# A change to a kernel

A Trainium2 kernel in raw Bass. Each change is traced through the code before it is run; then its result is given, and at the end why.

## The inputs

From the reference program:

~~~python
kernel_name = 'mk_seq_postln_d2_jaxref_r8_c25c16'
~~~

The reference program's inputs, by name, type and shape:

~~~text
L0_attn_x: float32 [8, 256, 128]
L0_attn_Wqkv: float32 [128, 384]
L0_attn_bqkv: float32 [384]
L0_attn_Wproj: float32 [128, 128]
L0_attn_bproj: float32 [128]
L0_ffn_W_exp: float32 [128, 512]
L0_ffn_b_exp: float32 [512]
L0_ffn_up_weights: float32 [9, 256, 2, 2]
L0_ffn_up_bias: float32 [512]
L0_ffn_down_weights: float32 [9, 256, 2, 2]
L0_ffn_W_con: float32 [512, 128]
L0_ffn_b_con: float32 [128]
L0_ffn_down_bias: float32 [128]
L1_attn_Wqa: float32 [128, 64]
L1_attn_Wqb: float32 [64, 128]
L1_attn_Wkva: float32 [128, 32]
L1_attn_Wkvb: float32 [32, 64]
L1_attn_Wout: float32 [128, 128]
L1_attn_bout: float32 [128]
L1_ffn_w_gate: int32 [384, 128]
L1_ffn_w_up: int32 [384, 128]
L1_ffn_w_down: int32 [128, 384]
~~~

## The kernel

This version passes the check below. Parts that the changes do not touch are left out, as marked.

~~~python
import numpy as np
import concourse.bass as bass
from concourse import mybir
from contextlib import ExitStack
NB = 8
T = 256
W = 128
P = 128
H = 16
D = W // H
TOK = NB * T
NT = TOK // P
QT = T // P
HU = 512
HC = HU // P
LOW = 7
HS = 384
SC = HS // P
DEQUANT = float(np.float32(1.0 / 127.0))
QLORA, KVLORA, KVH = 64, 32, 4
FT = 512
NF = TOK // FT
FS = FT // P
EPS = 1e-5
SCALE = float(D) ** -0.5
MASKED = -1e30
BATCHES = 2 * NB
HEADS = BATCHES * H
# ... lines 29 to 65 stand in the diff
    return n if rest == 0 and 0 <= n < NF else None
def block_kernel(nc, x_nat, x_t, ones, wqk0, wv0, bqk0, bv0, wproj, bproj, u0, d0, fac_u, fac_d, bfw, bup, bcon, bdown,
# ... lines 68 to 73 left out
    with ctx:
        def sb(name, shape, dt=F32):
            return ctx.enter_context(nc.sbuf_tensor(name, shape, dt))
        def sem(name):
            return ctx.enter_context(nc.semaphore(name))
# ... lines 79 to 88 left out
        down = sb("down", [P, HC, W])
# ... lines 90 to 95 left out
        bhid = sb("bhid", [P, HC])
        bcon_sb = sb("bcon_sb", [P, W])
        bdown_sb = sb("bdown_sb", [P, W])
        wup = sb("wup", [P, HU])
# ... lines 100 to 114 left out
        xt = sb("xt", [P, TOK])
        xb = sb("xb", [P, NT, W])
        qk = sb("qk", [P, 2, 2, T])
        ry = sb("ry", [P, 2, T])
        rs = sb("rs", [P, 2, T])
        QK = sb("QK", [P, QK_RING, GROUPS, 2, T])
        V = sb("V", [P, V_RING, 4, VPAD])
# ... lines 122 to 124 left out
        E = sb("E", [P, E_RING, 4, 2 * T])
        O = sb("O", [P, 2, 2, T])
        rec = sb("rec", [P, 4 * QT * 2, 2])
        at = sb("at", [P, QT, W])
        att = sb("att", [P, T])
        NA, N0, N1 = [{"r": sb(f"r_{k}", [P, n, W]), "stats": sb(f"stats_{k}", [P, n, 6]), "mv": sb(f"mv_{k}", [P, n, 2]),
                       "ve": sb(f"ve_{k}", [P, n]), "nm": sb(f"nm_{k}", [P, n]), "rstd": sb(f"rstd_{k}", [P, n]),
                       "ln": sb(f"ln_{k}", [P, 2, n, W])}
                      for k, n in (("a", QT), ("f", FS), ("g", QT))]
        hid0 = sb("hid0", [P, HC, FT])
        hid1 = sb("hid1", [P, 2, SC, T])
        th = sb("th", [P, 2, T])
        gated = sb("gated", [P, 2, T])
        SM = [ctx.enter_context(nc.psum_tensor(f"SM{i}", [P, 512], F32)) for i in range(S_RING)]
        ST = [ctx.enter_context(nc.psum_tensor(f"ST{i}", [P, 512], F32)) for i in range(S_RING)]
        G = [ctx.enter_context(nc.psum_tensor(f"G{i}", [P, 512], F32)) for i in range(2)]
        ld = {n: sem(f"ld_{n}") for n in ("x0", "x", "qk", "v", "id", "bf", "up", "bv", "bvc", "xb", "proj", "l1", "next", "rope", "gate")}
        zeros_ready, v_clean, half_ready = sem("zeros_ready"), sem("v_clean"), sem("half_ready")
        bv_ready, bproj_ready, xb0_ready, bnext_ready = sem("bv_ready"), sem("bproj_ready"), sem("xb0_ready"), sem("bnext_ready")
        bv_ps = sem("bv_ps")
        path_ready = [sem(f"path_ready{i}") for i in range(2)]
        mid_ready = sem("mid_ready")
        bx_ps, bx_out, bd_ps, bd_out = sem("bx_ps"), sem("bx_out"), sem("bd_ps"), sem("bd_out")
        up_ready, wup_ps, wup_ready, bhid_ready = sem("up_ready"), sem("wup_ps"), sem("wup_ready"), sem("bhid_ready")
        wl1_ps, wl1_ready, wf_ready = sem("wl1_ps"), sem("wl1_ready"), sem("wf_ready")
        pool_chain, dve_chain, act_chain = sem("pool_chain"), sem("dve_chain"), sem("act_chain")
        A = {n: sem(f"a_{n}") for n in (
            "qk_ps", "qk_out", "y_out", "rotated", "v_ps", "v_ready", "sm_ps", "max_done", "mt_ps", "mt_ready",
# ... lines 153 to 159 stand in the diff
        ones_in = [sem(f"ones_in{i}") for i in range(QK_RING)]
        m_in = [sem(f"m_in{i}") for i in range(4)]
        swapped = [sem(f"swapped{i}") for i in range(2)]
        stored = [sem(f"stored{i}") for i in range(2)]
        g_bank = {}
# ... lines 165 to 167 left out
        def layer(b):
            return b // NB
# ... lines 170 to 173 left out
        def _(sp):
# ... lines 175 to 178 left out
            late = [(ld["bv"], wproj_sb[:, :], wproj), (ld["bv"], bproj_sb[:, :], over_partitions(bproj)),
# ... lines 180 to 183 left out
            late += [(ld["next"], dst[:, :], over_partitions(src))
                     for dst, src in ((bcon_sb, bcon), (bdown_sb, bdown), (bout_sb, bout))]
            late += [(ld["next"], wout_sb[:, :], wout)]
            late += [(ld["l1"], dst[:, :], src)
# ... lines 188 to 224 stand in the diff
        def _(pe):
            claims = []
            def claim(task, semaphore, value):
                if len(claims) >= 2:
                    pe.wait_ge(*claims[-2])
                bank = G[len(claims) % 2]
                claims.append((semaphore, value))
                g_bank[task] = bank
# ... lines 233 to 239 stand in the diff
                        pe.wait_ge(A["max_done"], m - S_RING + 1)
                rows = slice(STRIP * j, STRIP * j + MAXROW)
                q = QK[rows, b % QK_RING, r, 0, c * P:(c + 1) * P]
                if layer(b) == 0:
                    cols, keys = slice(c * T, (c + 1) * T), slice(0, T)
# ... lines 245 to 251 stand in the diff
                if c == 0:
                    if m % 8 == 0:
                        n = m // 8
                        pe.wait_ge(m_in[n % 4], 16 * (n // 4 + 1))
                    if m % H == 0 and b < QK_RING:
                        pe.wait_ge(ones_in[b], 16)
                    if m >= S_RING:
                        pe.wait_ge(A["exp_done"], m - S_RING + 1)
                rows = slice(STRIP * j, STRIP * (j + 1))
                q0 = c * P if layer(b) == 1 else 0
                ins = nc.tensor.matmul(ST[m % S_RING][:, c * T:(c + 1) * T - q0], QK[rows, b % QK_RING, r, 1, c * P:(c + 1) * P],
# ... lines 263 to 306 stand in the diff
                        pe.wait_ge(ld["id"], 16)
                    pe.wait_ge(A["max_done"], 8 * (n + 1))
                    for q in range(QT):
                        ins = nc.tensor.transpose(bank[0:8, q * P:(q + 1) * P], mx[:, n % 2, q, :], id32[:, :])
                    ins.then_inc(A["mt_ps"], 1)
                if (b := batch_at(g, AT_T)) is not None:
                    bank = claim(("t", b), A["at_ready"], b + 1)
                    pe.wait_ge(A["o_ready"], 2 * (b + 1))
# ... lines 315 to 340 left out
                        ins = nc.tensor.transpose(bank[:, q * P:(q + 1) * P], NA["ln"][:, b % 2, q, :], id32[:, :])
                    ins.then_inc(A["xt_ps"], 1)
                if (b := batch_at(g, AT_QK)) is not None:
# ... lines 344 to 351 left out
                    else:
                        bank = claim(("qk", b), A["y_out"], b - NB + 1)
                        if b % 2 == 0:
                            pe.wait_ge(F0["xt_ready"], (b - NB) // 2 + 1)
                        if b == NB:
                            pe.wait_ge(wl1_ready, 1)
                    w = wqk_sb if layer(b) == 0 else wl1
# ... lines 359 to 365 stand in the diff
                    x0 = (b % NB) * T
                    for k in range(QT):
# ... lines 368 to 386 stand in the diff
                    for s in range(FS):
# ... lines 388 to 409 stand in the diff
                    bank = claim("bv", bproj_ready, 1)
                    pe.wait_ge(bv_ready, 1)
                    pe.wait_ge(ld["bv"], 32)
                    nc.tensor.matmul(bank[:, 0:W], bv_all[:, :], wproj_sb[:, :], start=True, stop=True).then_inc(bv_ps, 1)
                if g == JOIN:
                    bank = claim("join", wl1_ready, 1)
# ... lines 416 to 441 left out
        def _(act):
            act.dma_start(wqk_sb[:, :, :], wqk0).then_inc(ld["qk"], 16)
            act.dma_start(bqk_sb[:, :], bqk0).then_inc(ld["qk"], 16)
# ... lines 445 to 476 stand in the diff
                        act.wait_ge(m_in[(n - 2) % 4], 16 * ((n - 2) // 4 + 1))
                    act.activation(mt[:, n % 2, :], g_bank["mt", n][0:8, 0:T], ACT.Copy).then_inc(A["mt_ready"], 1)
                if (b := batch_at(g, AT_ATT)) is not None:
# ... lines 480 to 482 left out
                    act.activation(att[:, :], g_bank["att", b][:, 0:T], ACT.Copy).then_inc(A["att_ready"], 1)
# ... lines 484 to 487 left out
                if (b := batch_at(g, AT_QK)) is not None:
                    act.wait_ge(A["qk_ps"], b + 1)
                    if layer(b) == 0:
                        if b >= 2:
                            act.wait_ge(qk_in[(b - 2) % QK_RING], 16 * STRIPS * ((b - 2) // QK_RING + 1))
                        else:
                            act.wait_ge(ld["qk"], 32)
                        for s in range(2):
                            act.activation(qk[:, b % 2, s, :], g_bank["qk", b][:, s * T:(s + 1) * T], ACT.Identity,
                                           bias=bqk_sb[:, s:s + 1]).then_inc(A["qk_out"], 1)
                    else:
                        if b > NB:
# ... lines 500 to 506 stand in the diff
                    elif b == 0:
                        act.wait_ge(v_clean, 3)
# ... lines 509 to 524 stand in the diff
                        .then_inc(wl1_ready, 1)
                for i in range(2):
                    if g == BXU[i]:
                        act.wait_ge(bx_ps, i + 1)
                        act.activation(up[0][:, 2 * i:2 * i + 2, :],
                                       g_bank["bxu", i][:, 0:2 * (W + 1)].rearrange("p (c w) -> p c w", c=2), ACT.Copy).then_inc(bx_out, 1)
# ... lines 531 to 533 left out
                if g == TURN:
                    act.wait_ge(wup_ps, 1)
                    act.activation(wup[:, :], g_bank["turn"][:, :], ACT.Copy).then_inc(wup_ready, 1)
        @block.vector
        def _(dve):
            links = [0]
            def link(ins):
# ... lines 541 to 551 stand in the diff
            dve.wait_ge(v_clean, 1)
            for e in range(2):
                for x in range(2):
                    ones = V[:, :, 2 * x + e, :][:, :, 16 - 7 * e:16 - 7 * e + 8 * VCOL - 15]
                    ins = nc.vector.memset(ones[:, :, 0:8 * VCOL - 15:VCOL], 1.0)
                ins.then_inc(v_clean, 1)
# ... lines 558 to 565 stand in the diff
                    dve.wait_ge(A["sm_ps"], m + 1)
                    if m % 8 == 0 and n >= 2:
                        dve.wait_ge(A["mt_ps"], n - 1)
                    bank = SM[m % S_RING]
                    if layer(b) == 0:
                        ins = nc.vector.tensor_reduce(mx[:, n % 2, :, i], bank[:, :].rearrange("p (q k) -> p q k", q=QT),
                                                      AX.X, ALU.max, negate=True)
                    else:
                        if m == NB * H:
                            dve.wait_ge(ld["rope"], 48)
                        if m >= NB * H + 2:
                            dve.wait_ge(A["max_done"], m - 1)
                        for q, lo, hi in ((1, 0, T), (0, T, T + P)):
                            ins = nc.vector.tensor_tensor_reduce(
# ... lines 580 to 585 stand in the diff
                    link(nc.vector.reciprocal(rec[:, :, :], found[:, :, 2 * D:2 * D + 2]))
                    if b:
                        dve.wait_ge(A["att_ps"], b)
                    nc.vector.tensor_tensor(at[:, :, :].rearrange("p q (x e d) -> p (q x) e d", e=2, d=D),
                                            found[:, :, 0:2 * D].rearrange("p x (e d) -> p x e d", d=D),
                                            rec[:, :, :].unsqueeze(3).broadcast_to([P, 16, 2, D]), ALU.mult).then_inc(A["at_ready"], 1)
                if (b := batch_at(g, AT_PROJ)) is not None:
# ... lines 593 to 595 left out
                    if layer(b) == 1 and b % 2 == 0:
                        dve.wait_ge(F0["xb_ready"], (b - NB) // 2 + 1)
                    if b:
                        dve.wait_ge(A["ln_ready"], b)
                    x0 = QT * (b % NB)
# ... lines 601 to 638 stand in the diff
        @block.gpsimd
        def _(pool):
            links = [0]
            def link(ins):
                links[0] += 1
                ins.then_inc(pool_chain, 1)
                pool.wait_ge(pool_chain, links[0])
            def normalise(N, n, parity, ln_ready):
                nc.gpsimd.tensor_scalar(N["nm"][:, :], N["mv"][:, :, 0], -1.0, 0.0, ALU.mult, ALU.add)
                link(nc.gpsimd.tensor_scalar(N["ve"][:, :], N["mv"][:, :, 1], 1.0, EPS, ALU.mult, ALU.add))
                link(nc.gpsimd.tensor_tensor(N["rstd"][:, :], N["ve"][:, :], half[:, 0:n], ALU.pow))
                for s in range(n):
                    ins = nc.gpsimd.tensor_scalar(N["ln"][:, parity, s, :], N["r"][:, s, :], N["nm"][:, s:s + 1],
                                                  N["rstd"][:, s:s + 1], ALU.add, ALU.mult)
                ins.then_inc(ln_ready, 1)
            def paths(i):
                for s in range(1, LOW):
# ... lines 656 to 658 left out
                    src = (facs if s == 1 else path)[i][:, :, old]
                    pattern = "p c (b l) -> p c b l" if i == 0 else "p c (l b) -> p c l b"
                    wide = src.unsqueeze(2 + i).broadcast_to([P, HC, 2, n] if i == 0 else [P, HC, n, 2])
                    ins = nc.gpsimd.tensor_tensor(path[i][:, :, new].rearrange(pattern, b=2), wide,
# ... lines 663 to 666 left out
            def mix(src, dst, c, stage, n, done):
# ... lines 668 to 671 left out
                pairs = (slice(0, HC, 2), slice(1, HC, 2)) if stage == 0 else (slice(0, 2), slice(2, HC))
                for here, there in (pairs, pairs[::-1]):
                    ins = nc.gpsimd.tensor_tensor(other[:, here, 0:n], src[:, there], weight(1, here), ALU.mult)
                link(ins)
                ins = nc.gpsimd.tensor_tensor(dst, own[:, :, 0:n], other[:, :, 0:n], ALU.add)
                ins.then_inc(done, 1)
# ... lines 678 to 697 stand in the diff
                if (b := batch_at(g, AT_LN)) is not None:
                    if b == 0:
                        pool.wait_ge(half_ready, 1)
                    pool.wait_ge(A["var_ready"], b + 1)
                    if b >= 2:
                        pool.wait_ge(A["xt_ps"], b - 1)
                    normalise(NA, QT, b % 2, A["ln_ready"])
                    pool.wait_ge(A["ln_ready"], b + 1)
                    dst, src = xb[:, QT * (b % NB):QT * (b % NB + 1), :], NA["ln"][:, b % 2, :, :]
                    if layer(b) == 0:
                        if b == 0:
                            pool.wait_ge(bnext_ready, 1)
                        nc.gpsimd.tensor_tensor(dst, src, bcon_sb[:, :].unsqueeze(1).broadcast_to([P, QT, W]), ALU.add)\
                            .then_inc(A["xb_ready"], 1)
# ... lines 712 to 729 stand in the diff
                if g == XB_AT:
                    pool.wait_ge(ld["xb"], 16)
                    pool.wait_ge(bproj_ready, 1)
                    nc.gpsimd.tensor_tensor(xb[:, :, :], xb[:, :, :], bproj_sb[:, :].unsqueeze(1).broadcast_to([P, NT, W]), ALU.add)\
# ... lines 734 to 746 stand in the diff
                    pool.wait_ge(up_ready, 1)
                    mix(up[1][:, :, :], up[0][:, :, :], 0, 1, W + 1, up_ready)
                    pool.wait_ge(up_ready, 2)
                    nc.gpsimd.tensor_tensor(bhid[:, :], up[0][:, :, W], bup_sb[:, :], ALU.add).then_inc(bhid_ready, 1)
                if g == WF_AT:
# ... lines 752 to 799 left out
    (vh, vd), rows = _value_order()
# ... lines 801 to 842 left out
~~~

## The check

Each version is built for the chip and then run in the instruction-level simulator with its race detector on. The run must end, and the outputs must be finite and agree with the reference within bounds. A version can fail by a data race, a semaphore race, a deadlock, NaN or inf, wrong values, a read of memory that it has not written, or a refusal by the build. The simulator fills memory that was never written with NaN and refuses most reads of bytes that still belong to an earlier tile.

## Change 1, to the kernel above

~~~diff
--- before.py
+++ after.py
@@ -29,37 +29,25 @@
 QUADS = HEADS // 4
 STRIPS, GROUPS, STRIP = 4, 4, 32
 ROWS, MAXROW = D, STRIP - 1
-QK_RING, V_RING, E_RING, S_RING = 4, 3, 5, 3
+QK_RING, V_RING, E_RING, S_RING = 4, 3, 4, 3
 VCOL, VPAD = 32, 264
 FAC = 2 ** (LOW + 1) - 2
 LEAD = 18
-AT_QK, AT_QKIN, AT_ROPE = (-27, -35), (-26, -28), (None, -31)
-AT_MT, AT_V = (-7, 1), 3
-AT_PV = ((10, 18), (12, 20))
-AT_T, AT_ATT, AT_PROJ, AT_LN, AT_XT = (20, 22), (22, 24), (24, 26), (27, 28), (30, 31)
-AT_UP1, AT_DN1, AT_OUT1 = (34, 37, 39), 43, 46
-LAST_UP1, LAST_DN1, LAST_OUT1 = (32, 33, 34), 35, 36
-AT_UP0, AT_DN0, AT_LN0, AT_XT0 = (48, 49), 55, 58, 63
-MASK_LAG = 5
-BXU, BXD, TURN, JOIN, BV, XB_AT, WF_AT = (4, 5), 12, 20, -2, -4, 8, 30
-FIRST, FINAL = AT_QK[0], HEADS + 32
-SLOTS = range(FIRST, FINAL)
-def batch_at(g, offsets):
-    for b in range(BATCHES):
-        at = offsets[b // NB]
-        if at is not None and g == H * b + at:
-            return b
-    return None
+AT_QK, AT_QKIN, AT_ROPE = -36, (-34, -28), -32
+AT_MT, AT_V, AT_PV = (-10, -2), -6, (10, 18)
+AT_T, AT_ATT, AT_PROJ, AT_LN, AT_XT = 20, 22, 24, 26, 30
+AT_UP1, AT_DN1, AT_OUT1 = (32, 34, 36), 40, 44
+AT_UP0, AT_GELU, AT_DN0, AT_LN0, AT_XT0 = (48, 50, 52, 56), 58, (64, 68), 70, 76
+BXU, BXD, TURN, JOIN, BV, XB_AT, WF_AT, LATE = (4, 6), 12, 28, -2, -4, 8, 30, -30
+FIRST, FINAL = AT_QK, HEADS + 32
+STEPS = range(FIRST, FINAL, 2)
+def batch_at(g, offset, layers=(0, 1)):
+    b, rest = divmod(g - offset, H)
+    return b if rest == 0 and 0 <= b < BATCHES and b // NB in layers else None
 def half_at(g, offsets):
-    for b in range(BATCHES):
-        for t in range(2):
-            if g == H * b + offsets[t]:
-                return 2 * b + t
-    return None
-def ffn1_at(g, offset, last):
-    for b in range(NB):
-        if g == H * (NB + b) + (last if b == NB - 1 else offset):
-            return b
+    for t in range(2):
+        if (b := batch_at(g, offsets[t])) is not None:
+            return 2 * b + t
     return None
 def tile_at(g, offset):
     n, rest = divmod(g - offset, 2 * H)
@@ -153,7 +141,7 @@
             "st_ps", "exp_done", "masked", "pv_ps", "o_ready", "t_ps", "at_ready", "att_ps", "att_ready", "proj_ps",
             "res_done", "var_ready", "ln_ready", "xt_ps", "xt_ready", "xb_ready")}
         F0 = {n: sem(f"f0_{n}") for n in (
-            "up_ps", "hid_ready", "down_ps", "res_done", "var_ready", "ln_ready", "xt_ps", "xt_ready", "xb_ready")}
+            "up_ps", "pre_ready", "hid_ready", "down_ps", "res_done", "var_ready", "ln_ready", "xt_ps", "xt_ready", "xb_ready")}
         F1 = {n: sem(f"f1_{n}") for n in (
             "up_ps", "th_ready", "hid_ready", "down_ps", "res_done", "var_ready", "ln_ready")}
         qk_in = [sem(f"qk_in{i}") for i in range(QK_RING)]
@@ -188,37 +176,40 @@
                      for dst, src in ((wqa_sb, wqa_t), (wqb_sb, wqb), (wkva_sb, wkva_t), (wkvb_sb, wkvb))]
             late += [(ld["rope"], ropec_sb[:, :, :], rope_c), (ld["rope"], ropes_sb[:, :, :], rope_s),
                      (ld["rope"], mask_sb[:, :], causal), (ld["gate"], wi[:, :, :], wi_all)]
-            for g in SLOTS:
-                if (b := batch_at(g, AT_QKIN)) is not None:
-                    if b < NB:
-                        sp.wait_ge(A["qk_out"], 2 * (b + 1))
-                    else:
-                        sp.wait_ge(A["rotated"], b - NB + 1)
-                    if b < QK_RING:
-                        sp.wait_ge(zeros_ready, b + 1)
-                        sp.dma_start(QK[MAXROW:P:STRIP, b, :, 1, :], ones).then_inc(ones_in[b], 16)
-                    else:
-                        sp.wait_ge(A["st_ps"], H * (b - QK_RING + 1))
-                    for j in range(STRIPS):
-                        sp.dma_start(QK[STRIP * j:STRIP * j + ROWS, b % QK_RING, :, :, :], qk[j:P:STRIPS, b % 2, :, :])\
-                            .then_inc(qk_in[b % QK_RING], 16)
-                if (b := batch_at(g - 1, (None, AT_QK[1]))) is not None:
+            for g in STEPS:
+                for l in range(2):
+                    if (b := batch_at(g, AT_QKIN[l], (l,))) is not None:
+                        if l == 0:
+                            sp.wait_ge(A["qk_out"], 2 * (b + 1))
+                        else:
+                            sp.wait_ge(A["rotated"], b - NB + 1)
+                        if b < QK_RING:
+                            sp.wait_ge(zeros_ready, b + 1)
+                        else:
+                            sp.wait_ge(A["st_ps"], H * (b - QK_RING + 1))
+                        for j in range(STRIPS):
+                            sp.dma_start(QK[STRIP * j:STRIP * j + ROWS, b % QK_RING, :, :, :], qk[j:P:STRIPS, b % 2, :, :])\
+                                .then_inc(qk_in[b % QK_RING], 16)
+                        if b < QK_RING:
+                            sp.dma_start(QK[MAXROW:P:STRIP, b, :, 1, :], ones).then_inc(ones_in[b], 16)
+                if (b := batch_at(g - 2, AT_QK, (1,))) is not None:
                     sp.wait_ge(A["y_out"], b - NB + 1)
                     if b > NB:
                         sp.wait_ge(A["rotated"], b - NB)
                     for lo in (0, P // 2):
                         hi = P // 2 - lo
                         sp.dma_start(rs[lo:lo + P // 2, :, :], ry[hi:hi + P // 2, :, :]).then_inc(swapped[b % 2], 16)
-                if (n := half_at(g - 1, AT_MT)) is not None:
+                if (n := half_at(g - 2, AT_MT)) is not None:
                     b, t = divmod(n, 2)
                     sp.wait_ge(A["mt_ready"], n + 1)
                     sp.dma_start(QK[MAXROW:P:STRIP, b % QK_RING, 2 * t:2 * t + 2, 0, :], mt[:, n % 2, :]).then_inc(m_in[n % 4], 16)
-                if 0 <= g - FIRST - 3 < len(late):
-                    loaded, dst, src = late[g - FIRST - 3]
+                if 0 <= (i := (g - LATE) // 2) < len(late):
+                    loaded, dst, src = late[i]
                     sp.dma_start(dst, src).then_inc(loaded, 16)
-                if (b := ffn1_at(g, AT_OUT1, LAST_OUT1)) is not None:
-                    sp.wait_ge(F1["ln_ready"], b + 1)
-                    sp.dma_start(out[:, b * QT:(b + 1) * QT, :], N1["ln"][:, b % 2, :, :]).then_inc(stored[b % 2], 16)
+                if (b := batch_at(g, AT_OUT1, (1,))) is not None:
+                    i = b - NB
+                    sp.wait_ge(F1["ln_ready"], i + 1)
+                    sp.dma_start(out[:, i * QT:(i + 1) * QT, :], N1["ln"][:, i % 2, :, :]).then_inc(stored[i % 2], 16)
             for i in range(2):
                 sp.wait_ge(stored[i], 16 * NB // 2)
         @block.tensor
@@ -233,7 +224,7 @@
                 return bank
             def max_scores(m, c):
                 b, r, j = place(m)
-                if c == 0:
+                if c == 1:
                     if m % H == 0:
                         pe.wait_ge(qk_in[b % QK_RING], 16 * STRIPS * (b // QK_RING + 1))
                     if m >= S_RING:
@@ -245,7 +236,7 @@
                 else:
                     cols, keys = (slice(T, T + P), slice(0, P)) if c == 0 else (slice(0, T), slice(0, T))
                 ins = nc.tensor.matmul(SM[m % S_RING][:, cols], q, QK[rows, b % QK_RING, r, 1, keys], start=True, stop=True)
-                if c == 1:
+                if c == 0:
                     ins.then_inc(A["sm_ps"], 1)
             def exp_scores(m, c):
                 b, r, j = place(m)
@@ -263,44 +254,23 @@
                                        QK[rows, b % QK_RING, r, 0, q0:T], start=True, stop=True)
                 if c == 1:
                     ins.then_inc(A["st_ps"], 1)
-            def hidden0(n, c):
-                bank = claim(("up0", n, c), F0["hid_ready"], HC * n + c + 1)
-                if c == 0:
-                    pe.wait_ge(A["xt_ready"], 2 * (n + 1))
-                    if n == 0:
-                        pe.wait_ge(wup_ready, 1)
-                nc.tensor.matmul(bank[:, :], wup[:, c * P:(c + 1) * P], xt[:, n * FT:(n + 1) * FT],
-                                 start=True, stop=True).then_inc(F0["up_ps"], 1)
-            for g in SLOTS:
-                for c in range(2):
-                    if 0 <= g + LEAD - c < HEADS:
-                        max_scores(g + LEAD - c, c)
-                for c in range(2):
-                    if 0 <= g - c < HEADS:
-                        exp_scores(g - c, c)
-                if (n := tile_at(g, AT_UP0[1])) is not None:
-                    hidden0(n, 2)
-                    hidden0(n, 3)
-                for t in range(2):
-                    if (b := batch_at(g, tuple(o[t] for o in AT_PV))) is not None:
-                        n = 2 * b + t
-                        bank = claim(("pv", n), A["o_ready"], n + 1)
-                        if layer(b) == 0:
-                            pe.wait_ge(A["exp_done"], 8 * (n + 1))
-                        else:
-                            pe.wait_ge(A["masked"], 4 * (n - 2 * NB + 1))
-                        if t == 0:
-                            pe.wait_ge(A["v_ready"], b + 1)
-                        for e in range(2):
-                            for k in range(QT):
-                                q0 = k * P if layer(b) == 1 else 0
-                                for j in range(STRIPS):
-                                    col = VPAD * 2 * k + 256 * e + VCOL * (STRIPS * t + j)
-                                    values = V[:, b % V_RING, :, :].rearrange("p x c -> p (x c)")[:, col:col + VCOL]
-                                    ins = nc.tensor.matmul(bank[VCOL * j:VCOL * (j + 1), q0:T], values,
-                                                           E[:, (2 * n + e) % E_RING, j, k * T:(k + 1) * T - q0],
-                                                           start=(e == 0 and k == 0), stop=(e == 1 and k == QT - 1))
-                        ins.then_inc(A["pv_ps"], 1)
+            def filler(m, c):
+                j = m % STRIPS
+                rows = slice(STRIP * j, STRIP * j + MAXROW)
+                nc.tensor.matmul(ST[m % S_RING][:, c * T:(c + 1) * T], QK[rows, 0, 0, 1, c * P:(c + 1) * P], QK[rows, 0, 0, 0, :],
+                                 start=True, stop=True)
+            def scores(g):
+                for long in range(2):
+                    for m in (g + LEAD, g + LEAD + 1):
+                        if 0 <= m < HEADS:
+                            max_scores(m, 1 - long)
+                    for m in (g, g + 1):
+                        if 0 <= m < HEADS:
+                            exp_scores(m, long)
+                        elif -LEAD <= m < 0:
+                            filler(m, long)
+            for g in STEPS:
+                scores(g)
                 if (n := half_at(g, AT_MT)) is not None:
                     bank = claim(("mt", n), A["mt_ready"], n + 1)
                     if n == 0:
@@ -359,7 +329,12 @@
                     for s in range(2):
                         ins = nc.tensor.matmul(bank[:, s * T:(s + 1) * T], w[:, s, :], x, start=True, stop=True)
                     ins.then_inc(A["qk_ps"], 1)
-                if (b := batch_at(g, (AT_V, AT_V))) is not None:
+                if g == FIRST:
+                    pe.wait_ge(zeros_ready, QK_RING)
+                    for i in range(3):
+                        nc.tensor.matmul(ST[i][:, :], QK[:, QK_RING - 1, 0, 0, 0:P],
+                                         QK[:, QK_RING - 1, 0, :, :].rearrange("p s t -> p (s t)"), start=True, stop=True)
+                if (b := batch_at(g, AT_V)) is not None:
                     bank = claim(("v", b), A["v_ready"], b + 1)
                     if b == 0:
                         pe.wait_ge(ld["v"], 16)
@@ -368,19 +343,47 @@
                         ins = nc.tensor.matmul(bank[:, k * P:(k + 1) * P], xt[:, x0 + k * P:x0 + (k + 1) * P],
                                                wv_sb[:, :] if layer(b) == 0 else wl1[:, 2, :], start=True, stop=True)
                     ins.then_inc(A["v_ps"], 1)
-                if (n := tile_at(g, AT_UP0[0])) is not None:
-                    hidden0(n, 0)
-                    hidden0(n, 1)
-                if (n := tile_at(g, AT_DN0)) is not None:
-                    bank = claim(("dn0", n), F0["res_done"], n + 1)
-                    pe.wait_ge(F0["hid_ready"], HC * (n + 1))
-                    if n == 0:
-                        pe.wait_ge(bd_out, 1)
-                    for s in range(FS):
-                        for c in range(HC):
-                            ins = nc.tensor.matmul(bank[:, s * W:(s + 1) * W], hid0[:, c, s * P:(s + 1) * P], down[:, c, :],
-                                                   start=(c == 0), stop=(c == HC - 1))
-                    ins.then_inc(F0["down_ps"], 1)
+                if (n := half_at(g, AT_PV)) is not None:
+                    b, t = divmod(n, 2)
+                    bank = claim(("pv", n), A["o_ready"], n + 1)
+                    if layer(b) == 0:
+                        pe.wait_ge(A["exp_done"], 8 * (n + 1))
+                    else:
+                        pe.wait_ge(A["masked"], 4 * (n - 2 * NB + 1))
+                    if t == 0:
+                        pe.wait_ge(A["v_ready"], b + 1)
+                    for e in range(2):
+                        for k in range(QT):
+                            q0 = k * P if layer(b) == 1 else 0
+                            for j in range(STRIPS):
+                                col = VPAD * 2 * k + 256 * e + VCOL * (STRIPS * t + j)
+                                values = V[:, b % V_RING, :, :].rearrange("p x c -> p (x c)")[:, col:col + VCOL]
+                                ins = nc.tensor.matmul(bank[VCOL * j:VCOL * (j + 1), q0:T], values,
+                                                       E[:, (2 * n + e) % E_RING, j, k * T:(k + 1) * T - q0],
+                                                       start=(e == 0 and k == 0), stop=(e == 1 and k == QT - 1))
+                    ins.then_inc(A["pv_ps"], 1)
+                for c in range(HC):
+                    if (n := tile_at(g, AT_UP0[c])) is not None:
+                        bank = claim(("up0", n, c), F0["pre_ready"], HC * n + c + 1)
+                        if c == 0:
+                            pe.wait_ge(A["xt_ready"], 2 * (n + 1))
+                            if n == 0:
+                                pe.wait_ge(wup_ready, 1)
+                        nc.tensor.matmul(bank[:, :], wup[:, c * P:(c + 1) * P], xt[:, n * FT:(n + 1) * FT],
+                                         start=True, stop=True).then_inc(F0["up_ps"], 1)
+                for half_tile in range(2):
+                    if (n := tile_at(g, AT_DN0[half_tile])) is not None:
+                        bank = claim(("dn0", n, half_tile), F0["res_done"], 2 * n + half_tile + 1)
+                        if half_tile == 0:
+                            pe.wait_ge(F0["hid_ready"], n + 1)
+                            if n == 0:
+                                pe.wait_ge(bd_out, 1)
+                        for i in range(2):
+                            for c in range(HC):
+                                s = 2 * half_tile + i
+                                ins = nc.tensor.matmul(bank[:, i * W:(i + 1) * W], hid0[:, c, s * P:(s + 1) * P], down[:, c, :],
+                                                       start=(c == 0), stop=(c == HC - 1))
+                        ins.then_inc(F0["down_ps"], 1)
                 if (n := tile_at(g, AT_XT0)) is not None:
                     bank = claim(("xt0", n), F0["xt_ready"], n + 1)
                     pe.wait_ge(F0["ln_ready"], n + 1)
@@ -388,22 +391,24 @@
                         ins = nc.tensor.transpose(bank[:, s * P:(s + 1) * P], N0["ln"][:, n % 2, s, :], id32[:, :])
                     ins.then_inc(F0["xt_ps"], 1)
                 for c in range(SC):
-                    if (b := ffn1_at(g, AT_UP1[c], LAST_UP1[c])) is not None:
-                        bank = claim(("up1", b, c), F1["hid_ready"], SC * b + c + 1)
+                    if (b := batch_at(g, AT_UP1[c], (1,))) is not None:
+                        i = b - NB
+                        bank = claim(("up1", i, c), F1["hid_ready"], SC * i + c + 1)
                         if c == 0:
-                            pe.wait_ge(A["xt_ready"], NB + b + 1)
-                            if b == 0:
+                            pe.wait_ge(A["xt_ready"], b + 1)
+                            if i == 0:
                                 pe.wait_ge(wf_ready, 2)
                         for s in range(2):
                             ins = nc.tensor.matmul(bank[:, s * T:(s + 1) * T], wf[:, s, c * P:(c + 1) * P],
-                                                   xt[:, b * T:(b + 1) * T], start=True, stop=True)
+                                                   xt[:, i * T:(i + 1) * T], start=True, stop=True)
                         ins.then_inc(F1["up_ps"], 1)
-                if (b := ffn1_at(g, AT_DN1, LAST_DN1)) is not None:
-                    bank = claim(("dn1", b), F1["res_done"], b + 1)
-                    pe.wait_ge(F1["hid_ready"], SC * (b + 1))
+                if (b := batch_at(g, AT_DN1, (1,))) is not None:
+                    i = b - NB
+                    bank = claim(("dn1", i), F1["res_done"], i + 1)
+                    pe.wait_ge(F1["hid_ready"], SC * (i + 1))
                     for q in range(QT):
                         for c in range(SC):
-                            ins = nc.tensor.matmul(bank[:, q * W:(q + 1) * W], hid1[:, b % 2, c, q * P:(q + 1) * P],
+                            ins = nc.tensor.matmul(bank[:, q * W:(q + 1) * W], hid1[:, i % 2, c, q * P:(q + 1) * P],
                                                    wf[:, 2, c * W:(c + 1) * W], start=(c == 0), stop=(c == SC - 1))
                     ins.then_inc(F1["down_ps"], 1)
                 if g == BV:
@@ -445,32 +450,17 @@
             act.dma_start(bv_sb[:, :], bv0).then_inc(ld["bvc"], 16)
             act.wait_ge(half_ready, 1)
             act.activation(warm[:, :], half[:, 0:1], ACT.Exp).then_inc(act_chain, 1)
-            for g in SLOTS:
-                if 0 <= (m := g - 1) < HEADS:
-                    a, j = divmod(m, 4)
-                    b = m // H
-                    act.wait_ge(A["st_ps"], m + 1)
-                    if a >= E_RING:
-                        act.wait_ge(A["pv_ps"], (a - E_RING) // 2 + 1)
-                    n = 2 * T if layer(b) == 0 else T + P
-                    act.activation(E[:, a % E_RING, j, 0:n], ST[m % S_RING][:, 0:n], ACT.Exp, scale=SCALE)\
-                        .then_inc(A["exp_done"], 1)
-                if (n := tile_at(g, AT_UP0[1])) is not None:
-                    if n == 0:
-                        act.wait_ge(bhid_ready, 1)
-                    if n:
-                        act.wait_ge(F0["down_ps"], n)
-                    for c in range(HC):
-                        act.wait_ge(F0["up_ps"], HC * n + c + 1)
-                        act.activation(hid0[:, c, :], g_bank["up0", n, c][:, :], ACT.Gelu, bias=bhid[:, c:c + 1])\
-                            .then_inc(F0["hid_ready"], 1)
-                for t in range(2):
-                    if (b := batch_at(g, tuple(o[t] for o in AT_PV))) is not None:
-                        n = 2 * b + t
-                        act.wait_ge(A["pv_ps"], n + 1)
-                        if b >= 2:
-                            act.wait_ge(A["t_ps"], b - 1)
-                        act.activation(O[:, b % 2, t, :], g_bank["pv", n][:, 0:T], ACT.Copy).then_inc(A["o_ready"], 1)
+            for g in STEPS:
+                for m in (g, g + 1):
+                    if 0 <= m < HEADS:
+                        a, j = divmod(m, 4)
+                        b = m // H
+                        act.wait_ge(A["st_ps"], m + 1)
+                        if a >= E_RING:
+                            act.wait_ge(A["pv_ps"], (a - E_RING) // 2 + 1)
+                        n = 2 * T if layer(b) == 0 else T + P
+                        act.activation(E[:, a % E_RING, j, 0:n], ST[m % S_RING][:, 0:n], ACT.Exp, scale=SCALE)\
+                            .then_inc(A["exp_done"], 1)
                 if (n := half_at(g, AT_MT)) is not None:
                     act.wait_ge(A["mt_ps"], n + 1)
                     if n >= 2:
@@ -500,7 +490,7 @@
                             act.wait_ge(A["rotated"], b - NB)
                         act.activation(ry[:, :, :], g_bank["qk", b][:, :].rearrange("p (s t) -> p s t", s=2), ACT.Copy)\
                             .then_inc(A["y_out"], 1)
-                if (b := batch_at(g, (AT_V, AT_V))) is not None:
+                if (b := batch_at(g, AT_V)) is not None:
                     act.wait_ge(A["v_ps"], b + 1)
                     if b >= V_RING:
                         act.wait_ge(A["pv_ps"], 2 * (b - V_RING + 1))
@@ -509,16 +499,26 @@
                     values = V[:, b % V_RING, :, 0:256].rearrange("p x (s c) -> p x s c", c=VCOL)[:, :, :, 0:D]
                     act.activation(values, g_bank["v", b][:, 0:T].rearrange("p (x s d) -> p x s d", x=4, d=D), ACT.Copy)\
                         .then_inc(A["v_ready"], 1)
+                if (n := half_at(g, AT_PV)) is not None:
+                    b, t = divmod(n, 2)
+                    act.wait_ge(A["pv_ps"], n + 1)
+                    if b >= 2:
+                        act.wait_ge(A["t_ps"], b - 1)
+                    act.activation(O[:, b % 2, t, :], g_bank["pv", n][:, 0:T], ACT.Copy).then_inc(A["o_ready"], 1)
                 if (n := tile_at(g, AT_XT0)) is not None:
                     act.wait_ge(F0["xt_ps"], n + 1)
                     act.activation(xt[:, n * FT:(n + 1) * FT], g_bank["xt0", n][:, :], ACT.Copy).then_inc(F0["xt_ready"], 1)
                 for c in range(SC):
-                    if (b := ffn1_at(g, AT_UP1[c], LAST_UP1[c])) is not None:
-                        i = SC * b + c
+                    if (b := batch_at(g, AT_UP1[c], (1,))) is not None:
+                        i = SC * (b - NB) + c
                         act.wait_ge(F1["up_ps"], i + 1)
                         if i >= 2:
                             act.wait_ge(F1["hid_ready"], i - 1)
-                        act.activation(th[:, i % 2, :], g_bank["up1", b, c][:, 0:T], ACT.Tanh, scale=0.5).then_inc(F1["th_ready"], 1)
+                        act.activation(th[:, i % 2, :], g_bank["up1", b - NB, c][:, 0:T], ACT.Tanh, scale=0.5)\
+                            .then_inc(F1["th_ready"], 1)
+                if (n := tile_at(g, AT_GELU)) is not None:
+                    act.wait_ge(F0["pre_ready"], HC * (n + 1))
+                    act.activation(hid0[:, :, :], hid0[:, :, :], ACT.Gelu).then_inc(F0["hid_ready"], 1)
                 if g == JOIN:
                     act.wait_ge(wl1_ps, 1)
                     act.activation(wl1[:, :, :], g_bank["join"][:, 0:3 * W].rearrange("p (s w) -> p s w", s=3), ACT.Copy)\
@@ -541,11 +541,11 @@
                 links[0] += 1
                 ins.then_inc(dve_chain, 1)
                 dve.wait_ge(dve_chain, links[0])
-            def statistics(N, n, var_ready):
-                for s in range(n):
+            def statistics(N, first, n, var_ready):
+                for s in range(first, first + n):
                     ins = nc.vector.bn_stats(N["stats"][:, s, :], N["r"][:, s, :])
                 link(ins)
-                for s in range(n):
+                for s in range(first, first + n):
                     ins = nc.vector.bn_aggr(N["mv"][:, s, :], N["stats"][:, s, :])
                 ins.then_inc(var_ready, 1)
             nc.vector.memset(V[:, :, :, :], 0.0).then_inc(v_clean, 1)
@@ -558,8 +558,10 @@
             dve.wait_ge(ld["id"], 16)
             dve.wait_ge(ld["bvc"], 16)
             nc.vector.tensor_scalar(bv_all[:, :], id32[:, :], 0.0, bv_sb[:, 0:1], ALU.mult, ALU.add).then_inc(bv_ready, 1)
-            for g in SLOTS:
-                if 0 <= (m := g + LEAD - 1) < HEADS:
+            for g in STEPS:
+                for m in (g + LEAD, g + LEAD + 1):
+                    if not 0 <= m < HEADS:
+                        continue
                     b, r, j = place(m)
                     n = m // 8
                     i = 2 * j + r % 2
@@ -580,6 +582,19 @@
                                 out=masked_s[:, m % 2, lo:hi], in0=bank[:, lo:hi], in1=mask_sb[:, T + lo - hi:T], scale=-1.0,
                                 scalar=3.0e38, op0=ALU.add, op1=ALU.min, accum_out=mx[:, n % 2, q, i:i + 1])
                     ins.then_inc(A["max_done"], 1)
+                for c in range(SC):
+                    if (b := batch_at(g - 2, AT_UP1[c], (1,))) is not None:
+                        i = SC * (b - NB) + c
+                        bank = g_bank["up1", b - NB, c]
+                        dve.wait_ge(F1["th_ready"], i + 1)
+                        if c == 0 and b >= NB + 2:
+                            dve.wait_ge(F1["down_ps"], b - NB - 1)
+                        if i >= 2:
+                            dve.wait_ge(F1["hid_ready"], i - 1)
+                        link(nc.vector.scalar_tensor_tensor(out=gated[:, i % 2, :], in0=th[:, i % 2, :], scalar=1.0,
+                                                            in1=bank[:, 0:T], op0=ALU.add, op1=ALU.mult))
+                        nc.vector.tensor_tensor(hid1[:, b % 2, c, :], bank[:, T:2 * T], gated[:, i % 2, :], ALU.mult)\
+                            .then_inc(F1["hid_ready"], 1)
                 if (b := batch_at(g, AT_T)) is not None:
                     dve.wait_ge(A["t_ps"], b + 1)
                     found = g_bank["t", b][:, :].rearrange("p (x c) -> p x c", c=VCOL)
@@ -601,38 +616,38 @@
                     nc.vector.tensor_tensor(NA["r"][:, :, :], g_bank["proj", b][:, 0:T].rearrange("p (q w) -> p q w", q=QT),
                                             xb[:, x0:x0 + QT, :], ALU.add).then_inc(A["res_done"], 1)
                     dve.wait_ge(A["res_done"], b + 1)
-                    statistics(NA, QT, A["var_ready"])
-                if (n := tile_at(g, AT_DN0)) is not None:
-                    dve.wait_ge(F0["down_ps"], n + 1)
-                    dve.wait_ge(A["xb_ready"], 2 * (n + 1))
-                    if n:
-                        dve.wait_ge(F0["ln_ready"], n)
-                    nc.vector.tensor_tensor(N0["r"][:, :, :], g_bank["dn0", n][:, :].rearrange("p (s w) -> p s w", s=FS),
-                                            xb[:, FS * n:FS * (n + 1), :], ALU.add).then_inc(F0["res_done"], 1)
-                    dve.wait_ge(F0["res_done"], n + 1)
-                    statistics(N0, FS, F0["var_ready"])
-                for c in range(SC):
-                    if (b := ffn1_at(g, AT_UP1[c], LAST_UP1[c])) is not None:
-                        i = SC * b + c
-                        bank = g_bank["up1", b, c]
-                        dve.wait_ge(F1["th_ready"], i + 1)
-                        if c == 0 and b >= 2:
-                            dve.wait_ge(F1["down_ps"], b - 1)
-                        if i >= 2:
-                            dve.wait_ge(F1["hid_ready"], i - 1)
-                        link(nc.vector.scalar_tensor_tensor(out=gated[:, i % 2, :], in0=th[:, i % 2, :], scalar=1.0,
-                                                            in1=bank[:, 0:T], op0=ALU.add, op1=ALU.mult))
-                        nc.vector.tensor_tensor(hid1[:, b % 2, c, :], bank[:, T:2 * T], gated[:, i % 2, :], ALU.mult)\
-                            .then_inc(F1["hid_ready"], 1)
-                if (b := ffn1_at(g, AT_DN1, LAST_DN1)) is not None:
-                    dve.wait_ge(F1["down_ps"], b + 1)
-                    dve.wait_ge(A["xb_ready"], NB + b + 1)
-                    if b:
-                        dve.wait_ge(F1["ln_ready"], b)
-                    nc.vector.tensor_tensor(N1["r"][:, :, :], g_bank["dn1", b][:, 0:T].rearrange("p (q w) -> p q w", q=QT),
-                                            xb[:, QT * b:QT * (b + 1), :], ALU.add).then_inc(F1["res_done"], 1)
-                    dve.wait_ge(F1["res_done"], b + 1)
-                    statistics(N1, QT, F1["var_ready"])
+                    statistics(NA, 0, QT, A["var_ready"])
+                for c in range(HC):
+                    if (n := tile_at(g, AT_UP0[c])) is not None:
+                        if n == 0 and c == 0:
+                            dve.wait_ge(bhid_ready, 1)
+                        if n and c == 0:
+                            dve.wait_ge(F0["down_ps"], 2 * n)
+                        dve.wait_ge(F0["up_ps"], HC * n + c + 1)
+                        nc.vector.tensor_scalar(hid0[:, c, :], g_bank["up0", n, c][:, :], bhid[:, c:c + 1], None, ALU.add)\
+                            .then_inc(F0["pre_ready"], 1)
+                for half_tile in range(2):
+                    if (n := tile_at(g, AT_DN0[half_tile])) is not None:
+                        i = 2 * n + half_tile
+                        dve.wait_ge(F0["down_ps"], i + 1)
+                        dve.wait_ge(A["xb_ready"], 2 * (n + 1))
+                        if n:
+                            dve.wait_ge(F0["ln_ready"], n)
+                        part = slice(2 * half_tile, 2 * half_tile + 2)
+                        nc.vector.tensor_tensor(N0["r"][:, part, :], g_bank["dn0", n, half_tile][:, 0:T].rearrange("p (s w) -> p s w", s=2),
+                                                xb[:, 2 * i:2 * i + 2, :], ALU.add).then_inc(F0["res_done"], 1)
+                        dve.wait_ge(F0["res_done"], i + 1)
+                        statistics(N0, 2 * half_tile, 2, F0["var_ready"])
+                if (b := batch_at(g, AT_DN1, (1,))) is not None:
+                    i = b - NB
+                    dve.wait_ge(F1["down_ps"], i + 1)
+                    dve.wait_ge(A["xb_ready"], b + 1)
+                    if i:
+                        dve.wait_ge(F1["ln_ready"], i)
+                    nc.vector.tensor_tensor(N1["r"][:, :, :], g_bank["dn1", i][:, 0:T].rearrange("p (q w) -> p q w", q=QT),
+                                            xb[:, QT * i:QT * (i + 1), :], ALU.add).then_inc(F1["res_done"], 1)
+                    dve.wait_ge(F1["res_done"], i + 1)
+                    statistics(N1, 0, QT, F1["var_ready"])
                 if g == BV:
                     dve.wait_ge(bv_ps, 1)
                     nc.vector.tensor_tensor(bproj_sb[:, :], g_bank["bv"][:, 0:W], bproj_sb[:, :], ALU.add).then_inc(bproj_ready, 1)
@@ -678,20 +693,20 @@
             nc.gpsimd.memset(half[:, :], -0.5).then_inc(half_ready, 1)
             for i in range(QK_RING):
                 nc.gpsimd.memset(QK[:, i, :, :, :], 0.0).then_inc(zeros_ready, 1)
-            for g in SLOTS:
-                if g >= NB * H and (a := (g - MASK_LAG) // 4) >= NB * 4 and (g - MASK_LAG) % 4 == 0 and a < QUADS:
+            for g in STEPS:
+                if NB * H <= g - 4 < HEADS and g % 4 == 0:
+                    a = g // 4 - 1
                     pool.wait_ge(A["exp_done"], 4 * (a + 1))
                     for c in (0, T):
                         e = E[:, a % E_RING, :, c:c + P]
                         nc.gpsimd.affine_select(out=e, in_=e, pattern=[[0, 4], [1, P]], compare_op=ALU.is_ge,
                                                 fill=0.0, base=0, channel_multiplier=-1).then_inc(A["masked"], 1)
-                if (b := batch_at(g, AT_ROPE)) is not None:
+                if (b := batch_at(g, AT_ROPE, (1,))) is not None:
                     if b == NB:
                         pool.wait_ge(ld["rope"], 48)
                     i = b - NB
                     pool.wait_ge(swapped[b % 2], 32 * (i // 2 + 1))
-                    if b >= 2:
-                        pool.wait_ge(qk_in[(b - 2) % QK_RING], 16 * STRIPS * ((b - 2) // QK_RING + 1))
+                    pool.wait_ge(qk_in[(b - 2) % QK_RING], 16 * STRIPS * ((b - 2) // QK_RING + 1))
                     nc.gpsimd.tensor_tensor(ry[:, :, :], ry[:, :, :], ropec_sb[:, :, :], ALU.mult)
                     link(nc.gpsimd.tensor_tensor(rs[:, :, :], rs[:, :, :], ropes_sb[:, :, :], ALU.mult))
                     nc.gpsimd.tensor_tensor(qk[:, b % 2, :, :], ry[:, :, :], rs[:, :, :], ALU.add).then_inc(A["rotated"], 1)
@@ -712,18 +727,19 @@
                     else:
                         nc.gpsimd.tensor_scalar(dst, src, 1.0, 0.0, ALU.mult, ALU.add).then_inc(A["xb_ready"], 1)
                 if (n := tile_at(g, AT_LN0)) is not None:
-                    pool.wait_ge(F0["var_ready"], n + 1)
+                    pool.wait_ge(F0["var_ready"], 2 * (n + 1))
                     if n >= 2:
                         pool.wait_ge(F0["xt_ps"], n - 1)
                     normalise(N0, FS, n % 2, F0["ln_ready"])
                     pool.wait_ge(F0["ln_ready"], n + 1)
                     nc.gpsimd.tensor_tensor(xb[:, FS * n:FS * (n + 1), :], N0["ln"][:, n % 2, :, :],
                                             bout_sb[:, :].unsqueeze(1).broadcast_to([P, FS, W]), ALU.add).then_inc(F0["xb_ready"], 1)
-                if (b := ffn1_at(g, AT_DN1 + 1, LAST_DN1 + 1)) is not None:
-                    pool.wait_ge(F1["var_ready"], b + 1)
-                    if b >= 2:
-                        pool.wait_ge(stored[b % 2], 16 * (b // 2))
-                    normalise(N1, QT, b % 2, F1["ln_ready"])
+                if (b := batch_at(g - 2, AT_DN1, (1,))) is not None:
+                    i = b - NB
+                    pool.wait_ge(F1["var_ready"], i + 1)
+                    if i >= 2:
+                        pool.wait_ge(stored[i % 2], 16 * (i // 2))
+                    normalise(N1, QT, i % 2, F1["ln_ready"])
                 if g == BXU[0] - 2:
                     pool.wait_ge(ld["up"], 32)
                     paths(0)
@@ -734,13 +750,13 @@
                         .then_inc(xb0_ready, 1)
                     pool.wait_ge(ld["next"], 64)
                     nc.gpsimd.tensor_tensor(bcon_sb[:, :], bcon_sb[:, :], bdown_sb[:, :], ALU.add).then_inc(bnext_ready, 1)
-                if g == BXD - 3:
+                if g == BXD - 4:
                     pool.wait_ge(ld["bf"], 64)
                     paths(1)
                     mix(d_sb[:, :, :], up[1][:, :, 0:W], 1, 1, W, mid_ready)
                     pool.wait_ge(mid_ready, 1)
                     mix(up[1][:, :, 0:W], d_sb[:, :, :], 1, 0, W, mid_ready)
-                if g == BXD + 1:
+                if g == BXD + 2:
                     pool.wait_ge(mid_ready, 2)
                     pool.wait_ge(bx_out, 2)
                     mix(up[0][:, :, :], up[1][:, :, :], 0, 0, W + 1, up_ready)
~~~

### Trace

1. The hunks, in order.
 - Constants: `E_RING` 5 to 4, all slots even, `STEPS` in twos from -36 to 286, new `batch_at`/`half_at`.
 - `F0` gains `pre_ready`.
 - SP: offsets follow, the `ones` DMA moves behind the qk DMAs, and `late` is issued at one item per step from -30.
 - PE: `max_scores` does c=1 first. `filler` and three matmuls at `FIRST` write ST. PV moves after V. UP0 is spread over four steps and DN0 is split in halves.
 - ACT: two heads per step, and Gelu in place on `hid0`.
 - DVE: takes UP0's bias add into `hid0`, UP1 runs one step late, and `statistics` works on halves.
 - Pool: mask at g%4==0, and `var_ready` needs 2(n+1).

2. Slots. Every offset is even, so `STEPS` meets each one. The last are b=15: UP1 at 276, DN1 at 280, normalise at 282 (`g - 2`), out at 284, all below 288. The eight names ending in `LATE` get eight values. The pairs (-10,-2) and (10,18) have different residues mod 16, so `half_at` yields 2b+t once. Nothing is skipped.

3. Are the max-score wait and increment still on the right ends? `scores` calls `max_scores(m, 1 - long)`, so c=1 comes first and holds `qk_in` and `max_done`, while c=0 comes last and increments `sm_ps`. In layer 1, c=1 fills 0:256 and c=0 fills 256:384. The TensorE page states that matmuls complete in program order, so `sm_ps` covers both. For m=18 and 19 the `max_done` waits are 16 and 17, heads of earlier steps. `exp_scores` waits at c=0, called first, and increments at c=1.

4. Who wrote what `filler` reads? It starts at g=-18, on rows 32j to 32j+30 of slot 0. Just before it, `max_scores(0,1)` waits `qk_in[0]` >= 64, and `zeros_ready` >= 4 was waited for at `FIRST`. The `ones` and `mt` DMAs write rows 31, 63, 95 and 127 only, outside those rows. Batch 4 overwrites slot 0 after `st_ps` >= 16, and that increment follows all fillers on PE. Nobody reads ST before `st_ps` 1, and `exp_scores(0)` overwrites with `start=True`. Closed.

5. The matmuls at `FIRST` read slot 3 over all 128 rows, `ones` rows included. The DMAs for b=3 wait `qk_out` >= 8, hence `qk_ps` 4, issued by PE at g=12, long after. Widths are 128 and 512 columns, one bank. The reordered `ones` DMA follows the same waits and has its own semaphore, waited for at m%16==0. Closed.

6. Does the E ring of 4 lock? Quad 4 (m=16) waits `pv_ps` >= 1, from PV(0) at g=10, which needs `exp_done` 8. Quad 6 (m=24) waits 2, from PV(1) at g=18. In layer 1, PV(16) at 138 waits `masked` 4: quads 32 and 33 are masked at 132 and 136, needing `exp_done` 132 and 136, heads from steps up to 134. Quad 36 (m=144) waits `pv_ps` 17. The last mask is g=256, a=63. The mask finishes before the PV that gates the rewrite, so it does not race either.

7. UP0. DVE waits `bhid_ready`, then `up_ps` 4n+c+1, writes `hid0[:, c]` and increments `pre_ready`, which releases the claim. ACT waits 4(n+1), applies Gelu over 4x512 in place and increments `hid_ready`; PE waits n+1. For reuse, DVE waits `down_ps` >= 2n, two increments per tile: tile 1 starts at 80, tile 0's second half ran at 68. Operands are PSUM in, SBUF out, which VectorE may do.

8. DN0 halves. `res_done` 2n+h+1 matches DVE's i+1. N0's `r`, `stats` and `mv` are rewritten after `ln_ready` >= n, and Pool waits `var_ready` 2(n+1), both halves. XT0 of tile 3 falls at 172, before the QK of b=14 at 188; tile 0's at 76 precedes b=8 at 92.

9. Does a G claim wait on something later? The crowded stretch is 160 to 166.
 - 160: DN0h0, UP1c0.
 - 162: PV waits DN0h0 (DVE at 160); UP1c1 waits UP1c0's `hid_ready`, which DVE produces early in 162 after maxima whose matmuls are already issued.
 - 164: T waits PV; DN0h1 waits UP1c1, done by DVE at 164 before T; UP1c2 waits T's `at_ready`.
 - 166: MT waits DN0h1; ATT waits UP1c2, needing `th_ready` from ACT at 164.
 Each producer precedes. The steady pattern mod 16 (UP1 at 0, 2, 4; PV at 2; T at 4; MT and ATT at 6; PROJ and DN1 at 8; V and PV at 10; QK at 12; MT and XT at 14) closes likewise. `th[i%2]` waits `hid_ready` i-1, and `hid1` waits `down_ps` b-NB-1.

10. RoPE order for b=8: QK 92, swap 94, rotate 96, copy 100; the next `y_out` at 108 waits `rotated` 1. The Pool wait made unconditional concerns b-2 >= 6, already issued. MT: n is at 8n-10, its last maximum at 8n-12, its DMA at 8n-8, its reader at 8n.

11. Does slower `late` starve a consumer? Item i is issued at -30+2i. JOIN stands at -2, and its `l1` weights, if waited for there, must arrive before SP blocks on `mt_ready` 3 at g=8, which ACT produces from transposes that PE issues after JOIN. So the last `l1` item needs an index of 18 or less. The waits elsewhere count up 2, bf 4, xb 1 and next 4; with bv 2 and l1 4 that gives 17 items, last index 16, at g=2. Lines 180 to 183 are left out, so an extra item or two cannot be excluded; two would still fit. The printed lines give no deadlock. `ld["next"]` at Pool's step 8 is met earlier.

12. The setup chain keeps its order: Pool 2, 8, 14; PE 4, 6, 12, 28; `wup` before 48; `down` before 64; `bnext_ready` before the LN at 26. PSUM stays at 3+3+2 banks and SBUF shrinks. `g_bank` keys match between PE and the readers: ("up0",n,c), ("dn0",n,half), ("up1",i,c), ("dn1",i).

13. Weighing: no fault follows from any step. The riskiest new access is `filler` on slot 0, closed by `pe.wait_ge(qk_in[...])` in `max_scores(0, 1)` ahead of it and by `st_ps` before the slot's reuse. The remaining risk is the late `l1` load against JOIN. The forecast is a pass.

Verdict before the run: it passes the check (chance of passing: 82 in 100).

### Result

The version failed with a data race.

~~~text
PsumBankConflict: PSUM bank conflict (core 0): PE WRITE(ST0) and the earlier PE WRITE(ST0) both use PSUM bank 3, partitions 0-31, and nothing orders them: the earlier instruction is PE instruction #14 and engine PE is only synchronized with PE instructions through #12. PSUM collision: two Tensor Engine matmuls from different row tiles (stationary operands at SBUF partitions 64 and 32, tiling mode 32x128) write the same PSUM bank quadrant (partitions 0-127 and 0-127) without ordering. The PE array runs different row tiles of one tiling mode concurrently; on trn2 this is NRT error 1004 (PSUM_COLLISION) at 4 or more fp32 columns per matmul and silently wrong sums at 1-2 columns.
Prior Instruction I-310 :  PE Matmult out=[dt.float32@ST0_set+256:[[512, 128], [1, 256]]] in=[dt.float32@QK_set+524288:[[8192, 31], [1, 256]], dt.float32@QK_set+524672:[[8192, 31], [1, 128]]] start_tensor_calc=True stop_tensor_calc=True tile_size=(32, 128) tile_position=(64, 0) 
Current Instruction I-316 :  PE Matmult out=[dt.float32@ST0_set:[[512, 128], [1, 256]]] in=[dt.float32@QK_set+262144:[[8192, 31], [1, 256]], dt.float32@QK_set+262400:[[8192, 31], [1, 128]]] start_tensor_calc=True stop_tensor_calc=True tile_size=(32, 128) tile_position=(32, 0) 
  F
~~~

## Trying a fix

The message names two fillers. I-310 is `filler(-18, 1)`: bank -18 % 3 = 0, strip -18 % 4 = 2, partition 64. I-316 is `filler(-15, 0)`, one step later: bank 0 again, strip 1, partition 32. The only PE synchronisation between them comes from `max_scores(3, 1)`: `max_done` >= 1 covers #12, which carries the first `sm_ps`, and I-310 is #14. The new line `j = m % STRIPS` therefore moves each bank's fillers between row tiles, which program order on PE does not keep apart. The same holds where the last fillers meet `exp_scores(0)` to `exp_scores(2)`, which have no `exp_done` wait. A repair can keep one row tile per bank until the waits begin. Taking the strip of head `m % S_RING` covers both places.

~~~diff
--- before.py
+++ after.py
@@ -256,5 +256,5 @@
                     ins.then_inc(A["st_ps"], 1)
             def filler(m, c):
-                j = m % STRIPS
+                _, _, j = place(m % S_RING)
                 rows = slice(STRIP * j, STRIP * j + MAXROW)
                 nc.tensor.matmul(ST[m % S_RING][:, c * T:(c + 1) * T], QK[rows, 0, 0, 1, c * P:(c + 1) * P], QK[rows, 0, 0, 0, :],
~~~

Every filler on bank i now uses the strip of head i, the same one that `exp_scores(i)` uses first, so no two unordered row tiles of one tiling mode meet in an ST bank. From head 3 the `exp_done` wait orders the change of tile. The full-array writes at `FIRST` were already followed by fillers on all three banks without complaint. No semaphore count or space changes. The main risk is a later fault that this stop hid, such as the `l1` load. Chance of passing: 82 in 100.

The patched version passed the check.

The run confirms that one row tile per bank satisfies the check; the patched version was not run on a chip. The patch cures the fault without new waits and gives up the rotation of each bank's fillers over four strips. "The same holds" for `exp_scores(0)` to `exp_scores(2)` is too wide. At most head 1, where `filler(-2, 1)` comes before `exp_scores(1, 0)`, is left open: JOIN's claim on `bproj_ready` covers head 0, and `max_scores(21, 1)` covers head 2. Head 1 is ordered as well if JOIN, whose waits are left out, waits for an `l1` load that SP issues after its wait for `mt_ready` 2 at g=0, because the transposes behind `mt_ready` 2, which PE issues at g=-2, follow `filler(-2, 1)` on PE.

## Why change 1 failed

The PSUM page gives the rule: two TensorE writes from different row tiles of one tiling mode may not meet in one bank and quadrant unless software orders them. In the printed lines before the change only `exp_scores` wrote ST: heads 0 to 2 were the first writers of their banks, and every later head waited for `exp_done`. Discarded results are no excuse: the page measures error 1004 from 4 fp32 columns up, and these matmuls write 256. A chip is exposed too; how often the pair overlaps there was not run.

The trace in hindsight. Step 4 went wrong. It asked who wrote what `filler` reads, then dismissed its writes with "Nobody reads ST before `st_ps` 1, and `exp_scores(0)` overwrites with `start=True`. Closed." That assumed that write after write into one bank is safe on PE by queue order. The completion order cited in step 3 does not license this across row tiles.

Tabulating `m % 3` against `m % 4` for the fillers shows shared banks with differing rows. The reported pair is the first of several such filler pairs. Another pair, not reported, is `filler(-2, 1)` (row tile 64) before `exp_scores(1, 0)` (likely row tile 32, `place` being left out); whether it is unordered depends on the left-out waits of JOIN. The patched version takes both strips from `place(1)`, so this pair is closed whatever `place` returns.

For the ST writes of the `FIRST` matmuls, step 5 checked only width and the fit in one bank. Step 13 named the right access, but its two closing lines guard the QK slot, not ST.

To carry over. When dummy or warm-up matmuls are added that rotate over PSUM banks and row strips with different periods, list bank, partition quadrants and row tile for each. Within one tiling mode, either keep one row tile per bank and quadrant, or find a wait for the earlier write's completion or an explicit drain between writers of one bank and quadrant from different row tiles, even when nobody reads the results.
